# A change to a kernel

A Trainium2 kernel in raw Bass for eight cores. Each change is traced through the code before it is run; then its result is given, and at the end why.

## The inputs

The reference program's inputs, by name, type and shape, before any split over the cores:

~~~text
x: float32 [2, 256, 512]
ctx_2048: float32 [2, 4096, 512]
mask_1xSxS2_ff0: float32 [1, 256, 4096]
L0_xattn_Wq: float32 [512, 2048]
L0_xattn_bq: float32 [2048]
L0_xattn_Wk: float32 [512, 512]
L0_xattn_bk: float32 [512]
L0_xattn_Wv: float32 [512, 512]
L0_xattn_bv: float32 [512]
L0_xattn_Wo: float32 [2048, 512]
L0_xattn_qn_w: float32 [128]
L0_xattn_kn_w: float32 [128]
L0_attn_wq: float32 [512, 512]
L0_attn_wk: float32 [512, 512]
L0_attn_wv: float32 [512, 512]
L0_attn_wo: float32 [512, 512]
L0_attn_lambda_q1: float32 [16]
L0_attn_lambda_k1: float32 [16]
L0_attn_lambda_q2: float32 [16]
L0_attn_lambda_k2: float32 [16]
L0_attn_subln_w: float32 [32]
L0_ffn_w_gate_up: float32 [4096, 512]
L0_ffn_w_proj: float32 [512, 2048]
~~~

## The kernel

This version passes the check below. Parts that the changes do not touch are left out, as marked.

~~~python
from contextlib import ExitStack
import concourse.bass as bass
from concourse import mybir
F32 = mybir.dt.float32
F32R = mybir.dt.float32r
BF16 = mybir.dt.bfloat16
ALU = mybir.AluOpType
ACT = mybir.ActivationFunctionType
AX = mybir.AxisListType
P = 128
BANK = 512
B, S, D = 2, 256, 512
SE = 4096
NH, NKV, HD = 16, 4, 128
GROUP = NH // NKV
DC = D // P
QT = S // P
# ... lines 18 to 21 left out
PARTS = 4
ER = SE // PARTS
ET = ER // P
ECH = ER // BANK
UNITS = NKV * QT
USC = ECH * GROUP
SCORES = UNITS * USC
STEPS = UNITS * ET
# ... lines 30 to 42 left out
class Memory:
# ... lines 44 to 51 left out
    def sb(self, name, shape, dt=F32):
        return self.ctx.enter_context(self.nc.sbuf_tensor(f"{self.tag}_{name}", shape, dt))
    def ps(self, name, shape=(P, BANK), dt=F32):
        return self.ctx.enter_context(self.nc.psum_tensor(f"{self.tag}_{name}", list(shape), dt))
    def sem(self, name):
        self.sems.append(self.nc.alloc_semaphore(f"{self.tag}_{name}"))
        return self.sems[-1]
def f32(ap):
    return ap.bitcast(F32)
def cross_order():
    order = []
# ... lines 63 to 65 left out
        for what, lag in ternary_lag.items():
# ... lines 67 to 76 left out
    def add(part, text):
        for word in text.split():
            order.append((word[0], part, int(word[1:])))
    exponentials = (0, 1, 3, 4)
    for part in range(PARTS):
        last = part == PARTS - 1
        if part == 0:
            add(part, first)
        if part >= 1:
            add(part, "V3")
        add(part, late)
        for n in range(STEPS):
            u, e = n // ET, n % ET
            if n + LEAD < SCORES:
# ... lines 91 to 100 stand in the diff
                v, due = divmod(n - exponentials[r], ET)
                if due == 0 and 1 <= v + 1 < UNITS:
                    order.append(("E", part, (v + 1) * GROUP + r))
            order.append(("W", part, n))
            if e == ET - 1:
# ... lines 106 to 113 stand in the diff
                order.append(("B", part, u + 1))
            ternary(part * STEPS + n)
            if not last:
                add(part + 1, early.get(n, ""))
            else:
                if e == 4 and u >= 1:
                    order.append(("O", part, u - 1))
                if e == 5 and u >= 1:
                    add(part, "b12" if u == UNITS - 1 else "")
                    order.append(("Z", part, u - 1))
# ... lines 124 to 135 stand in the diff
    order = cross_order()
    with ExitStack() as ctx:
        m = Memory(nc, ctx, "x")
        kT_hi = m.sb("kT_hi", [P, NKV, ER], F32R)
        kT_lo = m.sb("kT_lo", [P, NKV, ER], F32R)
        v_hi = m.sb("v_hi", [P, ET, BANK], F32R)
        v_lo = m.sb("v_lo", [P, ET, BANK], F32R)
        pT_hi = m.sb("pT_hi", [P, 2, BANK], F32R)
# ... lines 144 to 150 stand in the diff
        bv_sb = m.sb("bv", [P, NKV])
        nw = m.sb("nw", [P, 2])
        qscale = m.sb("qscale", [P, 2])
# ... lines 154 to 179 left out
        wq_hi, wq_lo = ((a[:, DC:2 * DC, :], b[:, :, BANK:2 * BANK]) for a, b in ((v_hi, kT_hi), (v_lo, kT_lo)))
        bq_sb = mask_sb.rearrange("p t e -> p (t e)")
        x, xn, qb, qn = (o[:, 2 * i:2 * i + 2] for i in range(4))
# ... lines 183 to 188 stand in the diff
        rs = m.sb("rs", [P, NKV])
        max_old = m.sb("max_old", [P, UNITS, GROUP])
        max_mid = m.sb("max_mid", [P, UNITS, GROUP])
# ... lines 192 to 198 stand in the diff
        tabs = m.sb("tabs", [P, 2, BANK], BF16)
        tsign = m.sb("tsign", [P, 2, BANK], BF16)
        tscale = m.sb("tscale", [P, BANK], BF16)
        tdelta = m.sb("tdelta", [P, BANK], BF16)
        tkeep = m.sb("tkeep", [P, BANK], BF16)
# ... lines 204 to 207 left out
        ps_oT = m.ps("ps_oT")
        ps_k = m.ps("ps_k")
        ps_v = m.ps("ps_v")
        ps_turn = m.ps("ps_turn")
# ... lines 212 to 242 left out
        qT_ps = m.sem("qT_ps")
# ... lines 244 to 259 left out
        kn_done = m.sem("kn_done")
        kT_ps = m.sem("kT_ps")
        kT_hi_done = m.sem("kT_hi_done")
        kT_lo_done = m.sem("kT_lo_done")
# ... lines 264 to 267 left out
        scored = m.sem("scored")
        exp_done = m.sem("exp_done")
        pT_ps = m.sem("pT_ps")
        pT_hi_done = m.sem("pT_hi_done")
# ... lines 272 to 279 stand in the diff
        alpha_done = m.sem("alpha_done")
        total_scaled = m.sem("total_scaled")
        total_done = m.sem("total_done")
# ... lines 283 to 290 stand in the diff
        x1_done = m.sem("x1_done")
        d_small_in = m.sem("d_small_in")
# ... lines 293 to 318 left out
        block = ctx.enter_context(nc.Block())
        def heads(a):
# ... lines 321 to 326 stand in the diff
                if tile < PARTS * ET:
                    if tile >= 2:
# ... lines 329 to 331 left out
            def load_queries(n):
                if n < PARTS * UNITS:
                    sp.wait_ge(s_ps, (n - 1) * USC)
# ... lines 335 to 338 left out
            def load_mask(part):
                if part >= 1:
                    sp.wait_ge(scored, part * SCORES)
# ... lines 342 to 351 left out
            def load_output_weights(pair):
                sp.wait_ge(cT_lo_done, PARTS * ET)
# ... lines 354 to 358 left out
            sp.dma_start(bk_sb[:, :], bk.partition_broadcast(P)).then_inc(bk_in, 16)
# ... lines 360 to 365 left out
            def load_query_bias(g):
                cols = slice(g * BANK, (g + 1) * BANK)
                sp.dma_start(bq_sb[:, cols], bq[cols].partition_broadcast(P)).then_inc(bq_in, 16)
# ... lines 369 to 373 left out
            sp.dma_start(bv_sb[:, :], bv).then_inc(bv_in, 16)
# ... lines 375 to 383 left out
            for what, part, i in order:
# ... lines 385 to 393 left out
                elif what == "S" and i % USC == USC - 1:
# ... lines 395 to 397 left out
                    if i == SCORES - 1 and part == PARTS - 1:
                        sp.wait_ge(scored, PARTS * SCORES)
                        sp.dma_start(dw[0], ins["dweights"][0]).then_inc(dw_in[0], 16)
# ... lines 401 to 409 left out
                elif what == "Qg":
                    sp.wait_ge(tr_done, i + 1)
                    sp.dma_start(ternary_dram[i], tr[:, i % 2, :]).then_inc(t_stored[i % 2], 16)
# ... lines 413 to 419 stand in the diff
                    sp.wait_ge(pT_ps, PARTS * STEPS - ET)
                    for k in (1, 2):
                        sp.dma_start(dw[k], ins["dweights"][k]).then_inc(dw_in[k], 16)
# ... lines 423 to 425 left out
        def _(pe):
            turn_free = []
            v_free = []
            def wait_free(free, sem, count):
                for waited in free:
                    pe.wait_ge(*waited)
                free[:] = [(sem, count)]
# ... lines 433 to 448 left out
            for what, part, i in order:
# ... lines 450 to 471 left out
                elif what == "Y":
# ... lines 473 to 480 left out
                    last.then_inc(qT_ps, 1)
                elif what == "K":
# ... lines 483 to 487 left out
                    if part * ET + i >= 1:
                        pe.wait_ge(ssq_done, part * ET + i)
                    project(part * ET + i, ps_k, 0, k_ps)
                elif what == "V":
                    wait_free(v_free, v_lo_done, part * ET + i + 1)
                    project(part * ET + i, ps_v, 1, v_ps)
                elif what == "x":
                    tile = part * ET + i
                    pe.wait_ge(kn_done, tile + 1)
                    wait_free(turn_free, kT_lo_done, tile + 1)
# ... lines 498 to 501 left out
                elif what == "S":
# ... lines 503 to 509 left out
                    if u == 0:
                        pe.wait_ge(kT_lo_done, part * ET + (c + 1) * (ET // ECH))
                    if n >= 2:
                        pe.wait_ge(scored, n - 1)
# ... lines 514 to 518 left out
                elif what == "T":
                    n, u, e = part * STEPS + i, i // ET, i % ET
                    if e == 0:
                        pe.wait_ge(exp_done, (part * UNITS + u + 1) * GROUP)
# ... lines 523 to 530 left out
                elif what == "W":
# ... lines 532 to 534 left out
                    if u == 0:
                        pe.wait_ge(v_lo_done, part * ET + e + 1)
                    if e == 0 and n >= 1:
                        pe.wait_ge(oT_done, part * UNITS + u)
                    for k, (v, w) in enumerate(((v_hi, pT_hi), (v_lo, pT_hi), (v_hi, pT_lo))):
# ... lines 540 to 565 stand in the diff
                    pe.wait_ge(w_lo_done, 2 * DC + (g + 1) * GROUP)
                    if i < QT:
                        pe.wait_ge(ssq_done, PARTS * ET)
# ... lines 569 to 576 left out
                elif what == "b":
                    pe.wait_ge(scored, PARTS * SCORES)
                    for _ in range(i):
                        nc.tensor.matmul(ps_s[1][:, 0:P], ident16[:, :], ident16[:, :], start=True, stop=True)
                elif what == "h":
                    pe.wait_ge(d_xn_done, i + 1)
                    pe.wait_ge(scored, PARTS * SCORES)
                    if i >= 1:
                        pe.wait_ge(d_xT_done, i)
                    for c in range(DC):
                        last = nc.tensor.transpose(ps_s[0][:, c * P:(c + 1) * P], d_xn[:, i, c * P:(c + 1) * P],
                                                   ident[:, :])
                    last.then_inc(d_xT_ps, 1)
# ... lines 590 to 596 stand in the diff
                            last = nc.tensor.matmul(d_ps_q[i][:, j * ROWS:(j + 1) * ROWS],
                                                    dw[0][:, c, a * P:(a + 1) * P], d_xT[:, c, 0:ROWS],
                                                    start=(c == 0), stop=(c == DC - 1))
                    last.then_inc(d_q_ps, 1)
                elif what == "k":
                    pe.wait_ge(d_xT_done, i + 1)
                    pe.wait_ge(dw_in[1], 16)
                    pe.wait_ge(pT_lo_done, PARTS * STEPS)
                    pe.wait_ge(d_qm_done, DC)
                    for a in range(DC):
                        for c in range(DC):
                            last = nc.tensor.matmul(d_ps_k[i][:, a * P:(a + 1) * P], dw[1][:, c, a * P:(a + 1) * P],
                                                    d_xT[:, c, i * P:(i + 1) * P], start=(c == 0), stop=(c == DC - 1))
                    last.then_inc(d_k_ps, 1)
# ... lines 611 to 617 stand in the diff
                    last.then_inc(d_v_ps, 1)
        @block.scalar
        def _(act):
            def split(slot):
                for c in range(DC):
                    act.wait_ge(w_in[slot][c], 16)
                    nc.scalar.copy(w_hi[slot][:, c, :], w_raw[slot][:, c, :]).then_inc(w_hi_done, 1)
            for what, part, i in order:
                if what == "M":
                    split(i)
                elif what == "D":
                    for t in range(QT):
                        act.wait_ge(xT_ps, t + 1)
                        nc.scalar.copy(pT_hi[:, t, :], ps_pT[t][:, :]).then_inc(xT_hi_done, 1)
                elif what == "w":
# ... lines 633 to 635 left out
                    for c in range(DC):
                        nc.scalar.copy(wq_hi[i % 2][:, c, :], wq_raw[(i + 1) % NKV][:, c, :]).then_inc(wq_hi_done, 1)
                elif what == "G":
                    act.wait_ge(qb_done, i + 1)
                    if i >= 2:
                        act.wait_ge(qT_ps, i - 1)
# ... lines 642 to 648 left out
                elif what == "Y":
                    act.wait_ge(qT_ps, i + 1)
# ... lines 651 to 663 left out
                elif what == "V":
                    tile = part * ET + i
                    act.wait_ge(v_ps, tile + 1)
                    if part >= 1:
                        act.wait_ge(pv_done, part * STEPS - ET + i + 1)
                    nc.scalar.copy(v_hi[:, i, :], ps_v[:, :]).then_inc(v_hi_done, 1)
                elif what == "X":
# ... lines 671 to 674 left out
                    nc.scalar.copy(kT_hi[:, :, i * P:(i + 1) * P],
                                   ps_turn[:, :].rearrange("p (g n) -> p g n", g=NKV)).then_inc(kT_hi_done, 1)
                elif what == "E":
                    u, r = i // GROUP, i % GROUP
                    unit = part * UNITS + u
                    act.wait_ge(scored, part * SCORES + u * USC + USC - GROUP + r + 1)
                    if unit >= 2:
                        act.wait_ge(total_done, unit - 1)
                    nc.scalar.activation(p[:, u % 2, r, :], p[:, u % 2, r, :], ACT.Exp,
# ... lines 684 to 694 stand in the diff
                    act.wait_ge(pT_ps, n + 1)
# ... lines 696 to 713 stand in the diff
                        act.wait_ge(tback_done, i - 1)
                    nc.scalar.activation(tabs[:, i % 2, :], tw[:, :], ACT.Abs).then_inc(tabs_done, 1)
# ... lines 716 to 721 stand in the diff
                        act.wait_ge(y_ps, (g - 1) * QT)
                    else:
                        act.wait_ge(v_ps, PARTS * ET)
# ... lines 725 to 736 stand in the diff
                    nc.scalar.activation(lexp, dots, ACT.Exp).then_inc(lexp_done, 1)
                elif what == "h":
                    act.wait_ge(d_xT_ps, i + 1)
                    nc.scalar.copy(d_xT[:, :, i * P:(i + 1) * P], ps_s[0][:, :].rearrange("p (c n) -> p c n", c=DC))\
# ... lines 741 to 749 left out
        def _(dve):
            def split(slot):
                for c in range(DC):
                    dve.wait_ge(w_hi_done, slot * DC + c + 1)
                    nc.vector.tensor_tensor(w_lo[slot][:, c, :], w_raw[slot][:, c, :], f32(w_hi[slot][:, c, :]),
                                            ALU.subtract).then_inc(w_lo_done, 1)
            for what, part, i in order:
# ... lines 757 to 765 left out
                elif what == "N":
                    for t in range(QT):
                        dve.wait_ge(rstd_done, t + 1)
                        nc.vector.tensor_scalar(xn[:, t, :], x[:, t, :], mv[:, t, 0:1], rstd[:, t:t + 1],
                                                ALU.subtract, ALU.mult).then_inc(xn_done, 1)
# ... lines 771 to 775 left out
                elif what == "w":
                    if i >= 2:
                        dve.wait_ge(q_ps, (i - 1) * QT)
                    for c in range(DC):
                        dve.wait_ge(wq_hi_done, i * DC + c + 1)
                        nc.vector.tensor_tensor(wq_lo[i % 2][:, c, :], wq_raw[(i + 1) % NKV][:, c, :],
                                                f32(wq_hi[i % 2][:, c, :]), ALU.subtract).then_inc(wq_lo_done, 1)
                elif what == "G":
# ... lines 784 to 789 left out
                    nc.vector.tensor_tensor(qb[:, slot, :], ps_s[slot][:, :], bq_sb[:, g * BANK:(g + 1) * BANK],
                                            ALU.add).then_inc(qb_done, 1)
                elif what == "Y":
                    if i == 0:
                        dve.wait_ge(nw_in, 32)
                        nc.vector.tensor_tensor(qscale[:, 0:1], nw[:, 0:1], nw[:, 1:2], ALU.mult).then_inc(scale_done, 1)
# ... lines 796 to 808 left out
                elif what == "K":
                    tile = part * ET + i
                    dve.wait_ge(k_ps, tile + 1)
                    if tile >= 1:
                        dve.wait_ge(kn_done, tile)
                    else:
                        dve.wait_ge(bk_in, 16)
                    nc.vector.tensor_tensor(kb[:, :], ps_k[:, :], bk_sb[:, :], ALU.add).then_inc(kb_done, 1)
# ... lines 817 to 830 left out
                elif what == "X":
                    tile = part * ET + i
                    dve.wait_ge(kT_hi_done, tile + 1)
                    nc.vector.tensor_tensor(kT_lo[:, :, i * P:(i + 1) * P],
                                            ps_turn[:, :].rearrange("p (g n) -> p g n", g=NKV),
                                            f32(kT_hi[:, :, i * P:(i + 1) * P]), ALU.subtract).then_inc(kT_lo_done, 1)
                elif what == "S":
                    n, u, c, r = part * SCORES + i, i // USC, i // GROUP % ECH, i % GROUP
                    unit = part * UNITS + u
# ... lines 840 to 846 stand in the diff
                    if unit >= 2 and r == 0:
                        dve.wait_ge(pT_ps, (unit - 2) * ET + (c + 1) * (ET // ECH))
                    if c >= 1:
                        dve.wait_ge(scored, n - GROUP + 1)
                    dve.sem_inc(dve_waited, 1)
                    before, after = (max_old, max_mid) if c == 0 else (max_mid, max_new)
                    nc.vector.tensor_tensor_reduce(
                        out=p[:, u % 2, r, c * BANK:(c + 1) * BANK], in0=ps_s[n % 2][:, :],
# ... lines 855 to 866 stand in the diff
                    dve.wait_ge(pT_hi_done, n + 1)
                    nc.vector.tensor_tensor(pT_lo[:, n % 2, :], ps_pT[n % 2][:, :], f32(pT_hi[:, n % 2, :]),
                                            ALU.subtract).then_inc(pT_lo_done, 1)
# ... lines 870 to 879 left out
                elif what == "P":
                    slot, r = i // GROUP % 2, i % GROUP
# ... lines 882 to 905 stand in the diff
                    dve.wait_ge(tsign_done, PIECES)
                    nc.vector.tensor_reduce(half1, ident[:, :].rearrange("p (j c) -> p j c", c=DH), AX.X, ALU.add)\
                      .then_inc(d_setup, 1)
                    dve.wait_ge(d_setup, 1)
                    nc.vector.tensor_scalar(half, half1, float(DH) ** -0.5, None, ALU.mult).then_inc(d_setup, 1)
# ... lines 911 to 913 left out
                    nc.vector.tensor_tensor(prod, lam[:, 0:4:2, :], lam[:, 1:4:2, :], ALU.mult).then_inc(d_setup, 1)
# ... lines 915 to 917 left out
                    nc.vector.tensor_tensor(ldiff, lexp[:, 1:2], lexp[:, 0:1], ALU.subtract).then_inc(d_setup, 1)
# ... lines 919 to 923 left out
                    nc.vector.tensor_scalar(fold, fold1, factor[:, 0:1], None, ALU.mult).then_inc(d_setup, 1)
                    nc.vector.tensor_scalar(subs, sub, 1.0 - LAMBDA_INIT, None, ALU.mult).then_inc(d_setup, 1)
                elif what == "n":
                    dve.wait_ge(y_ps, UNITS - QT + i + 1)
                    dve.wait_ge(x_again, QT * 16)
                    nc.vector.tensor_tensor(o[:, i, :], ps_y[i][:, :], o[:, QT + i, :], ALU.add).then_inc(x1_done, 1)
# ... lines 930 to 935 left out
                    nc.vector.tensor_scalar(d_xn[:, i, :], o[:, i, :], d_mv[:, i, 0:1], d_rstd[:, i:i + 1],
                                            ALU.subtract, ALU.mult).then_inc(d_xn_done, 1)
                elif what == "m":
                    dve.wait_ge(d_q_ps, i + 1)
                    dve.wait_ge(pT_ps, PARTS * STEPS)
# ... lines 941 to 946 left out
        def _(pool):
            nc.gpsimd.memset(neghalf[:, :], -0.5).then_inc(ready, 1)
            nc.gpsimd.memset(headeps[:, :], HD * 1e-6).then_inc(ready, 1)
            nc.gpsimd.memset(ones[:, :], 1.0).then_inc(ready, 1)
            nc.gpsimd.memset(ident[:, :], 0.0).then_inc(cleared, 1)
            nc.gpsimd.memset(ident16[:, :], 0.0).then_inc(cleared, 1)
            nc.gpsimd.memset(blocks[:, :], 0.0).then_inc(blocks_done, 1)
            pool.wait_ge(cleared, 2)
# ... lines 955 to 970 stand in the diff
                        pool.wait_ge(mv_done, t + 1)
                        nc.gpsimd.tensor_scalar(veps[:, t:t + 1], mv[:, t, 1:2], LN_EPS, None, ALU.add)\
# ... lines 973 to 976 left out
                elif what == "G":
                    slot = i % 2
                    pool.wait_ge(qssq_done, i + 1)
                    nc.gpsimd.tensor_tensor(qvar[:, :], qssq[:, :], headeps[:, 0:GROUP], ALU.add).then_inc(qvar_done, 1)
                    pool.wait_ge(qvar_done, i + 1)
                    nc.gpsimd.tensor_tensor(qrs[:, :], qvar[:, :], neghalf[:, 0:GROUP], ALU.pow).then_inc(qrs_done, 1)
# ... lines 983 to 992 stand in the diff
                    nc.gpsimd.tensor_tensor(var[:, :], ssq[:, :], headeps[:, 0:NKV], ALU.add).then_inc(var_done, 1)
                    pool.wait_ge(var_done, tile + 1)
# ... lines 995 to 997 left out
                        pool.wait_ge(kT_ps, tile)
                    nc.gpsimd.tensor_tensor(heads(kn[:, :]), heads(kb[:, :]), over_heads(rs[:, :]), ALU.mult)\
# ... lines 1000 to 1029 stand in the diff
                      .then_inc(d_veps_done, 1)
                    pool.wait_ge(d_veps_done, i + 1)
                    nc.gpsimd.tensor_tensor(d_rstd[:, i:i + 1], d_veps[:, i:i + 1], neghalf[:, 0:1], ALU.pow)\
# ... lines 1033 to 1039 left out
                elif what == "Qf":
# ... lines 1041 to 1050 left out
                    nc.gpsimd.tensor_tensor(tr[:, i % 2, :], tdelta[:, :], tkeep[:, :], ALU.mult).then_inc(tr_done, 1)
def tail_stage(nc, ident, ident16, neghalf, ones, x1, spare, diff_inputs, dw_o_dram, dw_o_in, ternary_dram, out, stored):
    kT, v, qm, fold, subs = diff_inputs
    with ExitStack() as ctx:
# ... lines 1055 to 1097 left out
        exp_done = m.sem("exp_done")
# ... lines 1099 to 1146 left out
        def _(sp):
            sp.dma_start(dw_o[:, :, :], dw_o_dram).then_inc(dw_o_in, 16)
            for i in range(4):
                n = GU_PIECES // 4
                sp.dma_start(gu[:, i * n:(i + 1) * n].rearrange("p k c n -> p k (c n)"),
                             ternary_dram[i * n:(i + 1) * n].rearrange("k p n -> p k n")).then_inc(gu_in, 16)
            sp.dma_start(pr[:, :].rearrange("p k c n -> p k (c n)"),
                         ternary_dram[GU_PIECES:PIECES].rearrange("k p n -> p k n")).then_inc(pr_in, 16)
# ... lines 1155 to 1158 left out
        def _(dve):
# ... lines 1160 to 1163 left out
            def turning(n):
                dve.wait_ge(exp_done, n + 1)
                nc.vector.reciprocal(rsum[:, 2 * n:2 * n + 2], sums[:, 2 * n:2 * n + 2]).then_inc(rsum_done, 1)
                dve.wait_ge(rsum_done, n + 1)
                nc.vector.tensor_tensor(turn[:, 2 * n:2 * n + 2, :], fold[:, :].unsqueeze(1)
                                        .to_broadcast([P, 2, ROWS]), rsum[:, 2 * n:2 * n + 2].unsqueeze(2)
                                        .to_broadcast([P, 2, ROWS]), ALU.mult).then_inc(turn_done, 1)
# ... lines 1171 to 1207 left out
            turned = ps_zT[:, 0:DC * ROWS].rearrange("p (c n) -> p c n", c=DC)
# ... lines 1209 to 1256 left out
        def _(act):
# ... lines 1258 to 1288 left out
            def gate(n):
                act.wait_ge(g_ps, n + 1)
                nc.scalar.activation(en[:, n, :], ps_g[n], ACT.Exp, scale=-1.0).then_inc(en_done, 1)
            def parts(n):
                act.wait_ge(h_done, n + 1)
                nc.scalar.copy(hb[0][:, n, :], h[:, n, :]).then_inc(hb_done[0], 1)
                nc.scalar.activation(hsq[:, n, :], h[:, n, :], ACT.Square).then_inc(hsq_done, 1)
                act.wait_ge(hr_done, n + 1)
                nc.scalar.copy(hb[1][:, n, :], hr[:, n, :]).then_inc(hb_done[1], 1)
# ... lines 1298 to 1302 left out
        def _(pe):
            def score(n):
                a = n * 2 // HC
                if n >= 3:
                    pe.wait_ge(exp_done, n - 2)
# ... lines 1308 to 1313 left out
            def transpose(n):
                pe.wait_ge(turn_done, n + 1)
                if n >= 2:
                    pe.wait_ge(cT_done, n - 1)
                for j in range(2):
                    for t in range(QT):
                        k = (j * QT + t) * ROWS
                        last = nc.tensor.matmul(ps_c[n % 2][:, k:k + ROWS], e[:, 2 * n + j, t * P:(t + 1) * P],
                                                turn[:, 2 * n + j, :], start=True, stop=True)
                last.then_inc(cT_ps, 1)
# ... lines 1324 to 1346 left out
            pe.wait_ge(exp_done, PAIRS)
# ... lines 1348 to 1411 left out
def perceiver_layer(nc, ins, out):
    with ExitStack() as ctx:
        m = Memory(nc, ctx, "all")
        ident = m.sb("ident", [P, P])
# ... lines 1416 to 1423 left out
        dw = [mask_sb[:, :, :].rearrange("p t e -> p (t e)")]
        dw += [p[:, 0, i:i + 2, :].rearrange("p r e -> p (r e)") for i in (0, 2)]
        dw = [a.rearrange("p (c n) -> p c n", c=DC) for a in dw]
        dw_in = [m.sem(f"dw_in{i}") for i in range(4)]
        d_qm = p[:, 1, 0:2, :].rearrange("p r e -> p (r e)").rearrange("p (c j n) -> p c j n", c=DC, j=2 * HC)
        d_kT, d_v = (p[:, 1, i, :].rearrange("p (a b) -> p a b", a=a) for i, a in ((2, DC), (3, QT)))
        fold, subs = tw[:, 0:ROWS], tw[:, ROWS:ROWS + 1]
        diff_inputs = (d_kT, d_v, d_qm, fold, subs)
# ... lines 1432 to 1439 stand in the diff
    ins = {name: nc.dram_tensor(f"in_{name}", shape, F32, kind="ExternalInput").ap() for name, shape in shapes.items()}
    out = nc.dram_tensor("out", (ROWS, D), F32, kind="ExternalOutput").ap()
# ... lines 1442 to 1484 left out
~~~

## The check

Each version is built for the chip and then run in the instruction-level simulator with its race detector on. The run must end, and the outputs must be finite and agree with the reference within bounds. A version can fail by a data race, a semaphore race, a deadlock, NaN or inf, wrong values, a read of memory that it has not written, or a refusal by the build. The simulator fills memory that was never written with NaN and refuses most reads of bytes that still belong to an earlier tile.

## Change 1, to the kernel above

~~~diff
--- before.py
+++ after.py
@@ -91,10 +91,6 @@
                 order.append(("S", part, n + LEAD))
             if n + 2 < STEPS:
                 order.append(("T", part, n + 2))
-            if e == (1 if last else 4) and u >= 1:
-                order.append(("j", part, u - 1))
-            if last and e == 4 and u >= 1:
-                order.append(("y", part, u - 1))
             if not last and n in turned_keys:
                 order.append(("x", part + 1, turned_keys[n]))
             for r in range(GROUP):
@@ -106,8 +102,20 @@
                 order.append(("U", part, u))
             if n + 2 < STEPS:
                 order.append(("H", part, n + 2))
-            if e == (1 if last else 4) and u >= 1:
+            if e == 0 and part >= 1:
+                order.append(("a", part, u))
+            if e == 3 and part >= 1:
+                order.append(("R", part, u))
+            if e == (1 if last else 2) and u >= 1 and part >= 1:
                 order.append(("J", part, u - 1))
+            if e == 1 and last:
+                order.append(("r", part, u))
+            if e == 2 and last:
+                order.append(("g", part, u))
+            if e == 5 and last:
+                order.append(("t", part, u))
+            if e == 6 and part >= 1:
+                order.append(("F", part, u))
             if e == 6 and u + 1 < UNITS:
                 order.append(("A", part, u + 1))
             if e == 7 and u + 1 < UNITS:
@@ -124,12 +132,12 @@
                 add(part, {STEPS - 5: "c0", STEPS - 1: "n0"}.get(n, ""))
                 if n in output_weights:
                     order.append(("P", part, output_weights.index(n)))
-        if not last:
-            add(part, "j7 J7")
-    add(PARTS - 1, "b10 j7 J7 b8 h0 b14 q0 y7 O7 q1 Z7 m0 m1 k0 n1 h1 v0 k1 v1")
+        if 1 <= part and not last:
+            add(part, "J7")
+    add(PARTS - 1, "b10 J7 b8 h0 b14 O7 Z7 q0 q1 m0 m1 k0 n1 h1 v0 k1 v1")
     return order
 def cross_attention_stage(nc, ident, ident16, neghalf, headeps, ones, p, mask_sb, o, tw, ins, q_dram, ternary_dram,
-                          dw, dw_in, diff_inputs):
+                          factor_dram, dw, dw_in, diff_inputs):
     d_kT, d_v, d_qm, fold, subs = diff_inputs
     x_dram, context, mask, Wq, bq, Wkv, bk, bv, Wo, ffn_w = (
         ins[n] for n in ("x", "context", "mask", "Wq", "bq", "Wkv", "bk", "bv", "Wo", "ffn_w"))
@@ -144,7 +152,7 @@
         pT_lo = m.sb("pT_lo", [P, 2, BANK], F32R)
         q = m.sb("q", [P, 2, 2, BANK], F32R)
         oT = m.sb("oT", [P, BANK])
-        oN = m.sb("oN", [P, BANK])
+        alphaB = m.sb("alphaB", [P, BANK])
         w_hi = [m.sb(f"w_hi{i}", [P, DC, BANK], F32R) for i in range(2)]
         w_lo = [m.sb(f"w_lo{i}", [P, DC, BANK], F32R) for i in range(2)]
         bk_sb = m.sb("bk", [P, BANK])
@@ -183,6 +191,7 @@
         wo_raw = c_in
         oF_hi, oF_lo = cT_hi[:, 0].rearrange("p c n -> p (c n)"), cT_lo[:, 0].rearrange("p c n -> p (c n)")
         kb = m.sb("kb", [P, BANK])
+        rB = kb
         kn = m.sb("kn", [P, BANK])
         ssq = m.sb("ssq", [P, NKV])
         var = m.sb("var", [P, NKV])
@@ -192,7 +201,6 @@
         max_new = m.sb("max_new", [P, UNITS, GROUP])
         total = m.sb("total", [P, UNITS, GROUP])
         rtotal = m.sb("rtotal", [P, UNITS, GROUP])
-        beta = m.sb("beta", [P, UNITS, GROUP])
         part_sum = m.sb("part_sum", [P, 2, GROUP])
         diff = m.sb("diff", [P, 2, GROUP])
         alpha = m.sb("alpha", [P, 2, GROUP])
@@ -272,8 +280,11 @@
         pT_lo_done = m.sem("pT_lo_done")
         pv_done = m.sem("pv_done")
         oT_done = m.sem("oT_done")
-        oN_ps = m.sem("oN_ps")
-        oN_done = m.sem("oN_done")
+        alpha_stored = [m.sem(f"alpha_stored{i}") for i in range(2)]
+        alphaB_in = m.sem("alphaB_in")
+        rtotal_stored = [m.sem(f"rtotal_stored{i}") for i in range(2)]
+        rB_in = m.sem("rB_in")
+        o_summed = m.sem("o_summed")
         init_done = m.sem("init_done")
         diff_done = m.sem("diff_done")
         max_kept = m.sem("max_kept")
@@ -283,8 +294,6 @@
         o_scaled = m.sem("o_scaled")
         joined = m.sem("joined")
         rtotal_done = m.sem("rtotal_done")
-        beta_done = m.sem("beta_done")
-        oF_ps = m.sem("oF_ps")
         oF_hi_done = m.sem("oF_hi_done")
         oF_lo_done = m.sem("oF_lo_done")
         y_ps = m.sem("y_ps")
@@ -321,6 +330,10 @@
             return a.rearrange("p (h d) -> p h d", d=HD)
         def over_heads(a):
             return a.unsqueeze(2).to_broadcast([P, GROUP, HD])
+        def by_head(a):
+            return a.rearrange("p (h q) -> p h q", h=GROUP)
+        def turned(a):
+            return a.rearrange("p (q h) -> p h q", h=GROUP)
         @block.sync
         def _(sp):
             def load_context(tile):
@@ -413,7 +426,7 @@
                 elif what == "P" and i % 2 == 1 and i + 1 < NH:
                     load_output_weights((i + 1) // 2)
                 elif what == "O" and i == 2 * QT - 1:
-                    sp.wait_ge(oF_ps, 2 * QT)
+                    sp.wait_ge(oF_lo_done, 2 * QT)
                     for t in range(QT):
                         sp.dma_start(o[:, QT + t, :], x_dram[t]).then_inc(x_again, 16)
                 elif what == "T" and part == PARTS - 1 and i == STEPS - ET - 1:
@@ -540,26 +553,11 @@
                         last = nc.tensor.matmul(ps_oT[:, :], v[:, e, g * HD:(g + 1) * HD], w[:, n % 2, :],
                                                 start=(e == 0 and k == 0), stop=(e == ET - 1 and k == 2))
                     last.then_inc(pv_done, 1)
-                elif what == "j":
-                    unit = part * UNITS + i
-                    pe.wait_ge(oT_done, unit + 1)
-                    wait_free(turn_free, oN_done, unit + 1)
-                    for r in range(GROUP):
-                        last = nc.tensor.transpose(ps_turn[:, r * P:(r + 1) * P], oT[:, r * P:(r + 1) * P],
-                                                   ident[:, :])
-                    last.then_inc(oN_ps, 1)
                 elif what == "Qc":
                     pe.wait_ge(tabs_done, i + 1)
                     wait_free(v_free, tscale_done, i + 1)
                     nc.tensor.matmul(ps_v[:, :], blocks[:, :], tabs[:, i % 2, :], start=True, stop=True)\
                       .then_inc(tsum_ps, 1)
-                elif what == "y":
-                    pe.wait_ge(joined, part * UNITS + i + 1)
-                    wait_free(turn_free, oF_lo_done, i + 1)
-                    for r in range(GROUP):
-                        last = nc.tensor.transpose(ps_turn[:, r * P:(r + 1) * P], o[:, i, r * HD:(r + 1) * HD],
-                                                   ident[:, :])
-                    last.then_inc(oF_ps, 1)
                 elif what == "Z":
                     g, t = i // QT, i % QT
                     pe.wait_ge(oF_lo_done, i + 1)
@@ -590,7 +588,7 @@
                 elif what == "q":
                     pe.wait_ge(d_xT_done, 1)
                     pe.wait_ge(dw_in[0], 16)
-                    pe.wait_ge(oT_done, PARTS * UNITS)
+                    pe.wait_ge(o_summed, UNITS)
                     for j in range(2):
                         a = 2 * i + j
                         for c in range(DC):
@@ -611,7 +609,7 @@
                 elif what == "v":
                     pe.wait_ge(d_xT_done, i + 1)
                     pe.wait_ge(dw_in[2], 16)
-                    pe.wait_ge(oF_lo_done, UNITS)
+                    pe.wait_ge(kT_lo_done, PARTS * ET)
                     for c in range(DC):
                         last = nc.tensor.matmul(d_ps_v[i][:, :], d_xT[:, c, i * P:(i + 1) * P], dw[2][:, c, :],
                                                 start=(c == 0), stop=(c == DC - 1))
@@ -684,11 +682,15 @@
                                          bias=max_new[:, u, r:r + 1], scale=-1.0,
                                          accum_out=part_sum[:, u % 2, r:r + 1]).then_inc(exp_done, 1)
                 elif what == "B":
-                    unit = part * UNITS + i
-                    act.wait_ge(diff_done, unit + 1)
-                    if unit >= 2:
-                        act.wait_ge(o_scaled, unit - 1)
-                    nc.scalar.activation(alpha[:, unit % 2, :], diff[:, unit % 2, :], ACT.Exp).then_inc(alpha_done, 1)
+                    if part == 0:
+                        act.wait_ge(scored, (i + 1) * USC)
+                    else:
+                        k = (part - 1) * UNITS + i
+                        act.wait_ge(diff_done, k + 1)
+                        if k >= 2:
+                            act.wait_ge(alpha_stored[k % 2], k // 2 * 16)
+                            act.wait_ge(total_scaled, k - 1)
+                        nc.scalar.activation(alpha[:, k % 2, :], diff[:, k % 2, :], ACT.Exp).then_inc(alpha_done, 1)
                     nc.scalar.copy(max_old[:, i, :], max_new[:, i, :]).then_inc(max_kept, 1)
                 elif what == "H":
                     n = part * STEPS + i
@@ -696,18 +698,16 @@
                     if n >= 2:
                         act.wait_ge(pv_done, n - 1)
                     nc.scalar.copy(pT_hi[:, n % 2, :], ps_pT[n % 2][:, :]).then_inc(pT_hi_done, 1)
-                elif what == "U":
-                    unit = part * UNITS + i
-                    act.wait_ge(pv_done, (unit + 1) * ET)
-                    if unit >= 1:
-                        act.wait_ge(oN_ps, unit)
+                elif what == "U" and part == 0:
+                    act.wait_ge(pv_done, (i + 1) * ET)
+                    act.wait_ge(qT_ps, UNITS)
+                    nc.scalar.copy(o[:, i, :], ps_oT[:, :]).then_inc(oT_done, 1)
+                elif what == "U" and (part < PARTS - 1 or i < UNITS - 1):
+                    k = (part - 1) * UNITS + i
+                    act.wait_ge(pv_done, (part * UNITS + i + 1) * ET)
+                    if k >= 1:
+                        act.wait_ge(joined, k)
                     nc.scalar.copy(oT[:, :], ps_oT[:, :]).then_inc(oT_done, 1)
-                elif what == "J" and part < PARTS - 1:
-                    unit = part * UNITS + i
-                    act.wait_ge(oN_ps, unit + 1)
-                    if unit >= 1:
-                        act.wait_ge(joined, unit)
-                    nc.scalar.copy(oN[:, :], ps_turn[:, :]).then_inc(oN_done, 1)
                 elif what == "Qb":
                     act.wait_ge(tw_in, (i + 1) * 16)
                     if i >= 2:
@@ -716,6 +716,28 @@
                     if i >= 2:
                         act.wait_ge(tkept_done, i - 1)
                     nc.scalar.activation(tsign[:, i % 2, :], tw[:, :], ACT.Sign).then_inc(tsign_done, 1)
+                elif what == "a":
+                    k = (part - 1) * UNITS + i
+                    act.wait_ge(alpha_done, k + 1)
+                    nc.scalar.dma_start(factor_dram[k % 2], alpha[:, k % 2, :]).then_inc(alpha_stored[k % 2], 16)
+                elif what == "R":
+                    k = (part - 1) * UNITS + i
+                    act.wait_ge(alpha_stored[k % 2], (k // 2 + 1) * 16)
+                    if k >= 1:
+                        act.wait_ge(o_scaled, k)
+                    nc.scalar.dma_start(alphaB[:, :], factor_dram[k % 2].rearrange("q h -> (q h)").partition_broadcast(P))\
+                      .then_inc(alphaB_in, 16)
+                elif what == "g":
+                    act.wait_ge(rtotal_done, i + 1)
+                    nc.scalar.dma_start(factor_dram[2 + i % 2], rtotal[:, i, :]).then_inc(rtotal_stored[i % 2], 16)
+                elif what == "t":
+                    act.wait_ge(rtotal_stored[i % 2], (i // 2 + 1) * 16)
+                    if i >= 1:
+                        act.wait_ge(joined, (PARTS - 2) * UNITS + i)
+                    else:
+                        act.wait_ge(kn_done, PARTS * ET)
+                    nc.scalar.dma_start(rB[:, :], factor_dram[2 + i % 2].rearrange("q h -> (q h)").partition_broadcast(P))\
+                      .then_inc(rB_in, 16)
                 elif what == "P":
                     g, r = i // GROUP, i % GROUP
                     if g >= 2:
@@ -725,12 +747,12 @@
                     act.wait_ge(wo_in, (i // 2 + 1) * 16)
                     nc.scalar.copy(w_hi[g % 2][:, r, :], wo_raw[:, i % 2, :]).then_inc(w_hi_done, 1)
                 elif what == "O":
-                    act.wait_ge(oF_ps, i + 1)
+                    act.wait_ge(joined, (part - 1) * UNITS + i + 1)
                     if i >= 1:
                         act.wait_ge(y_ps, i)
                     if i == 0:
                         act.wait_ge(bv_in, 16)
-                    nc.scalar.activation(oF_hi[:, :], ps_turn[:, :], ACT.Identity,
+                    nc.scalar.activation(oF_hi[:, :], o[:, i, :], ACT.Identity,
                                          bias=bv_sb[:, i // QT:i // QT + 1]).then_inc(oF_hi_done, 1)
                 elif what == "c":
                     act.wait_ge(d_setup, 5)
@@ -840,7 +862,7 @@
                     dve.wait_ge(s_ps, n + 1)
                     if i == 0:
                         dve.wait_ge(mask_in, (part + 1) * QT * 16)
-                        dve.wait_ge(init_done, 3)
+                        dve.wait_ge(init_done, 1)
                         dve.wait_ge(wq_lo_done, NKV * DC)
                         if part >= 1:
                             dve.wait_ge(max_kept, part * UNITS)
@@ -855,12 +877,12 @@
                         in1=mask_sb[:, u % QT, c * BANK:(c + 1) * BANK], scale=-1.0,
                         scalar=before[:, u, r:r + 1], op0=ALU.add, op1=ALU.min,
                         accum_out=after[:, u, r:r + 1]).then_inc(scored, 1)
-                elif what == "A":
-                    unit = part * UNITS + i
-                    dve.wait_ge(scored, (unit + 1) * USC)
-                    if unit >= 2:
-                        dve.wait_ge(alpha_done, unit - 1)
-                    nc.vector.tensor_tensor(diff[:, unit % 2, :], max_new[:, i, :], max_old[:, i, :], ALU.subtract)\
+                elif what == "A" and part >= 1:
+                    k = (part - 1) * UNITS + i
+                    dve.wait_ge(scored, (part * UNITS + i + 1) * USC)
+                    if k >= 2:
+                        dve.wait_ge(alpha_done, k - 1)
+                    nc.vector.tensor_tensor(diff[:, k % 2, :], max_new[:, i, :], max_old[:, i, :], ALU.subtract)\
                       .then_inc(diff_done, 1)
                 elif what == "H":
                     n = part * STEPS + i
@@ -882,24 +904,27 @@
                     dve.wait_ge(w_hi_done, 2 * DC + i + 1)
                     nc.vector.tensor_tensor(w_lo[slot][:, r, :], wo_raw[:, i % 2, :], f32(w_hi[slot][:, r, :]),
                                             ALU.subtract).then_inc(w_lo_done, 1)
-                elif what == "U" and part == PARTS - 1:
+                elif what == "r":
                     dve.wait_ge(total_done, part * UNITS + i + 1)
                     nc.vector.reciprocal(rtotal[:, i, :], total[:, i, :]).then_inc(rtotal_done, 1)
                 elif what == "J" and part == PARTS - 1:
-                    unit = part * UNITS + i
-                    dve.wait_ge(rtotal_done, i + 1)
-                    dve.wait_ge(oN_ps, unit + 1)
-                    dve.wait_ge(joined, unit)
-                    nc.vector.tensor_tensor(heads(oN[:, :]), heads(ps_turn[:, :]), over_heads(rtotal[:, i, :]),
-                                            ALU.mult).then_inc(oN_done, 1)
-                    dve.wait_ge(oN_done, unit + 1)
-                    dve.wait_ge(o_scaled, unit + 1)
-                    nc.vector.tensor_tensor(o[:, i, :], o[:, i, :], oN[:, :], ALU.add).then_inc(joined, 1)
+                    k = (part - 1) * UNITS + i
+                    dve.wait_ge(o_scaled, k + 1)
+                    if i < UNITS - 1:
+                        dve.wait_ge(oT_done, part * UNITS + i + 1)
+                        nc.vector.tensor_tensor(o[:, i, :], oT[:, :], o[:, i, :], ALU.add).then_inc(o_summed, 1)
+                    else:
+                        dve.wait_ge(pv_done, PARTS * STEPS)
+                        nc.vector.tensor_tensor(o[:, i, :], ps_oT[:, :], o[:, i, :], ALU.add).then_inc(o_summed, 1)
+                    dve.wait_ge(o_summed, i + 1)
+                    dve.wait_ge(rB_in, (i + 1) * 16)
+                    nc.vector.tensor_tensor(by_head(o[:, i, :]), by_head(o[:, i, :]), turned(rB[:, :]), ALU.mult)\
+                      .then_inc(joined, 1)
                 elif what == "O":
                     dve.wait_ge(oF_hi_done, i + 1)
                     if i == 0:
                         dve.wait_ge(bv_in, 16)
-                    nc.vector.scalar_tensor_tensor(oF_lo[:, :], ps_turn[:, :], bv_sb[:, i // QT:i // QT + 1],
+                    nc.vector.scalar_tensor_tensor(oF_lo[:, :], o[:, i, :], bv_sb[:, i // QT:i // QT + 1],
                                                    f32(oF_hi[:, :]), ALU.add, ALU.subtract).then_inc(oF_lo_done, 1)
                 elif what == "c":
                     dve.wait_ge(scored, PARTS * SCORES)
@@ -955,16 +980,15 @@
             for a in (ident, ident16):
                 nc.gpsimd.affine_select(out=a[:, :], in_=a[:, :], compare_op=ALU.not_equal, fill=1.0, base=0,
                                         pattern=[[-1, P]], channel_multiplier=1).then_inc(ready, 1)
-            nc.gpsimd.memset(total[:, :, :], 0.0).then_inc(init_done, 1)
             nc.gpsimd.memset(max_old[:, :, :], HUGE).then_inc(init_done, 1)
             pool.wait_ge(blocks_done, 1)
-            pool.wait_ge(init_done, 2)
+            pool.wait_ge(init_done, 1)
             for half in range(2):
                 nc.gpsimd.memset(blocks[half * QG:(half + 1) * QG, half * QG:(half + 1) * QG], 1.0)\
                   .then_inc(blocks_done, 1)
             pool.wait_ge(blocks_done, 3)
             pool.wait_ge(ready, 5)
-            pool.wait_ge(init_done, 2)
+            pool.wait_ge(init_done, 1)
             for what, part, i in order:
                 if what == "L":
                     for t in range(QT):
@@ -983,10 +1007,6 @@
                     pool.wait_ge(qrs_done, i + 1)
                     nc.gpsimd.tensor_tensor(heads(qn[:, slot, :]), heads(qb[:, slot, :]), over_heads(qrs[:, :]),
                                             ALU.mult).then_inc(qn_done, 1)
-                elif what == "I":
-                    pool.wait_ge(qT_ps, UNITS)
-                    nc.gpsimd.memset(o[:, :, :], 0.0).then_inc(init_done, 1)
-                    pool.wait_ge(init_done, 3)
                 elif what == "K":
                     tile = part * ET + i
                     pool.wait_ge(ssq_done, tile + 1)
@@ -1000,30 +1020,30 @@
                       .then_inc(kn_done, 1)
                 elif what == "B":
                     unit = part * UNITS + i
-                    pool.wait_ge(alpha_done, unit + 1)
-                    nc.gpsimd.tensor_tensor(total[:, i, :], total[:, i, :], alpha[:, unit % 2, :], ALU.mult)\
+                    if part == 0:
+                        pool.wait_ge(exp_done, (unit + 1) * GROUP)
+                        nc.gpsimd.tensor_copy(total[:, i, :], part_sum[:, i % 2, :]).then_inc(total_done, 1)
+                        continue
+                    k = (part - 1) * UNITS + i
+                    pool.wait_ge(alpha_done, k + 1)
+                    nc.gpsimd.tensor_tensor(total[:, i, :], total[:, i, :], alpha[:, k % 2, :], ALU.mult)\
                       .then_inc(total_scaled, 1)
-                    pool.wait_ge(total_scaled, unit + 1)
+                    pool.wait_ge(total_scaled, k + 1)
                     pool.wait_ge(exp_done, (unit + 1) * GROUP)
                     nc.gpsimd.tensor_tensor(total[:, i, :], total[:, i, :], part_sum[:, i % 2, :], ALU.add)\
                       .then_inc(total_done, 1)
-                elif what == "U" and part == PARTS - 1:
-                    unit = part * UNITS + i
-                    pool.wait_ge(alpha_done, unit + 1)
-                    pool.wait_ge(rtotal_done, i + 1)
-                    nc.gpsimd.tensor_tensor(beta[:, i, :], alpha[:, unit % 2, :], rtotal[:, i, :], ALU.mult)\
-                      .then_inc(beta_done, 1)
-                    pool.wait_ge(beta_done, i + 1)
-                    nc.gpsimd.tensor_tensor(heads(o[:, i, :]), heads(o[:, i, :]), over_heads(beta[:, i, :]), ALU.mult)\
+                elif what == "F":
+                    k = (part - 1) * UNITS + i
+                    pool.wait_ge(alphaB_in, (k + 1) * 16)
+                    if part == 1:
+                        pool.wait_ge(oT_done, i + 1)
+                    nc.gpsimd.tensor_tensor(by_head(o[:, i, :]), by_head(o[:, i, :]), turned(alphaB[:, :]), ALU.mult)\
                       .then_inc(o_scaled, 1)
                 elif what == "J" and part < PARTS - 1:
-                    unit = part * UNITS + i
-                    pool.wait_ge(alpha_done, unit + 1)
-                    nc.gpsimd.tensor_tensor(heads(o[:, i, :]), heads(o[:, i, :]), over_heads(alpha[:, unit % 2, :]),
-                                            ALU.mult).then_inc(o_scaled, 1)
-                    pool.wait_ge(o_scaled, unit + 1)
-                    pool.wait_ge(oN_done, unit + 1)
-                    nc.gpsimd.tensor_tensor(o[:, i, :], o[:, i, :], oN[:, :], ALU.add).then_inc(joined, 1)
+                    k = (part - 1) * UNITS + i
+                    pool.wait_ge(o_scaled, k + 1)
+                    pool.wait_ge(oT_done, part * UNITS + i + 1)
+                    nc.gpsimd.tensor_tensor(o[:, i, :], o[:, i, :], oT[:, :], ALU.add).then_inc(joined, 1)
                 elif what == "n":
                     pool.wait_ge(d_mv_done, i + 1)
                     nc.gpsimd.tensor_scalar(d_veps[:, i:i + 1], d_mv[:, i, 1:2], LN_EPS, None, ALU.add)\
@@ -1432,8 +1452,9 @@
         stored = m.sem("stored")
         q_dram = nc.dram_tensor("q_dram", (UNITS, 2, P, BANK), F32, kind="Internal").ap()
         ternary_dram = nc.dram_tensor("ternary_dram", (PIECES, P, BANK), BF16, kind="Internal").ap()
+        factor_dram = nc.dram_tensor("factor_dram", (4, P, GROUP), F32, kind="Internal").ap()
         cross_attention_stage(nc, ident, ident16, neghalf, headeps, ones, p, mask_sb, o, tw, ins, q_dram,
-                              ternary_dram, dw, dw_in[0:3], diff_inputs)
+                              ternary_dram, factor_dram, dw, dw_in[0:3], diff_inputs)
         tail_stage(nc, ident, ident16, neghalf, ones, o[:, 0:QT], p[:, 0], diff_inputs, ins["dweights"][3], dw_in[3],
                    ternary_dram, out, stored)
 def build_program(nc, shapes):
~~~

### Trace

1. Hunks in order.
 - Order list: "j", "y" go; "J" stays only for part >= 1; "a", "R", "F" come for part >= 1 and "r", "g", "t" for the last part. The tail order moves Z7 before q0 and q1.
 - Buffers: `oN` and `beta` go, `alphaB` comes (2 KiB per partition each for `oN` and `alphaB`), `rB = kb`, and DRAM `factor_dram` (4, P, GROUP).
 - Semaphores: four go, seven come (`alpha_stored` x2, `alphaB_in`, `rtotal_stored` x2, `rB_in`, `o_summed`).
 - SP: the x reload waits `oF_lo_done`.
 - PE: the "j" and "y" transposes into `ps_turn` go; "q" waits `o_summed`, "v" waits `kT_lo_done`.
 - ACT: "B", "U", "O" are reworked; four DMA branches come.
 - DVE: "S", "A", "r", "J", "O" change. Pool: memsets of `total` and `o` go; "B", "F", "J" change.

2. Layout. `ps_oT` holds head dims on partitions and (head, query) on the free axis. Previously it was turned to query rows, then turned back by "y". Now `o` stays unturned. Factors are [query, head]; `factor_dram` flattened is q*4+h, and `turned` reads it as h, q with steps 1 and 4. `by_head(o)` has the same [128, 4, 128] shape. "O" then adds `bv_sb` per partition to the same layout that `ps_turn` held. The values agree: o = part 0, then o*alpha + oT, then times 1/total.

3. Who initialises `o` and `total`? Part 0 "U" writes `o[:, i, :]` after `act.wait_ge(qT_ps, UNITS)`, which retires x, xn, qb and qn in the same bytes. Part 0 Pool "B" writes `total` by `tensor_copy` after `exp_done` (unit+1)*4. Both precede any read: F in part 1 waits `oT_done` i+1. `init_done` now reaches 1, and every printed wait asks for 1. This closes.

4. Counts of `oT_done`. It rises 8 per part for parts 0 to 2 and 7 in the last, so 31. PE "W" at e == 0 asks part*8+u, at most 31. The former wait for 32 in "q" is replaced by `o_summed` 8. DVE J for i = 7 does not wait for 32 but `pv_done` PARTS*STEPS and reads `ps_oT` directly; "q" after that waits `o_summed`. No starved wait.

5. Alpha, k = (part-1)*8+i. DVE A(k) waits `alpha_done` k-1; B(k) waits `alpha_stored[k%2]` k//2*16. For k = 2 that is 16, the store of k = 0; for k = 23 it is 176, eleven stores of odd k (1 to 21). `total_scaled` k-1 covers Pool's read of k-2. In part 0, B waits `scored` (i+1)*USC before copying `max_new`, and E(i) stands before B(i) on ACT, a strict FIFO engine in the Trainium skill's TensorE page.

6. Could a(k) overwrite `factor_dram[k%2]` while R(k-2) still reads it? "a" only waits `alpha_done`. R(k-1), earlier on ACT, waits `o_scaled` k-1, which is F(k-2); F(k-2) waited `alphaB_in` (k-1)*16. The read has landed, so this is closed. R(k) itself waits the store's full (k//2+1)*16; the skill's DMA page makes the full multiple of 16 the sign that data landed. Only one R is in flight, since R(k) waits `o_scaled` k.

7. `rB` is `kb`. t(0) waits `kn_done` PARTS*ET, so the last `kn` product has read `kb`; `ssq` precedes it through `rs`. t(i) waits `joined` 16+i, the multiply that read `rB` for i-1. g(i) writes `factor_dram[2+i%2]` after t(i-1) waited J(i-2), which waited `rB_in` (i-1)*16. For i = 7 the chain is the same. Whether hidden scratch shares `kb` is left out.

8. `joined` has two writers: Pool to 16, then DVE. Can DVE's 17th come before Pool's 16th? DVE J(0) waits `oT_done` 25; that U has k = 16 and waits `joined` 16, reachable only by Pool's increments. So Pool is finished first.

9. `oT` reuse. U(k) waits `joined` k, so J(k-1) has read `oT`. F(k) in part 2 reads `o[i]` that J(i) of part 1 wrote: U(k-1), earlier on ACT than R(k), waited `joined` k-1 = 7+i >= i+1. For i = 0 that is 7 >= 1. F and J on Pool work on the same partitions, and J waits `o_scaled` before reading.

10. Deadlock by hand in the last part, unit i: ACT t(i-1) at e = 5 waits J(i-2), placed at e = 1 of unit i-1. DVE J(i-1) at e = 1 of unit i waits F (e = 6), U (e = 7) and t, all earlier in the order. U(i-1) waits `pv_done`, whose H copies were issued two steps ahead, before J. At the end: J7, then h0 needs n0, which needs `y_ps` 7 from Z6; O7 needs `joined` 24; Z7, then q0. Every wait points backwards.

11. Lost waits. O0 writes `oF_hi` in `cT_hi`; formerly `oF_ps` proved the projections done. Now `joined` 17 follows `oT_done` 25 and `pv_done`, and matmuls complete in program order, per the Trainium skill's TensorE page; K and V for the last part precede those matmuls because S waits `kT_lo_done` and W waits `v_lo_done`. O(i) waits `y_ps` i as before. "v" waits `kT_lo_done`, the last printed `ps_turn` reader, and Z7 before it already waited `oF_lo_done` 8. The x reload into o[2:4] waits `oF_lo_done` 4; DVE "O" follows `oF_hi_done`, so both readers are finished.

12. Legality: Pool touches only SBUF; DVE J7 has one PSUM tensor input, the limit per the skill's PSUM page. DMA operands are SBUF and DRAM. `alphaB` replaces `oN` byte for byte. Net semaphores rise by three; the total cannot be formed. Reuse of the new order letters in left-out handlers cannot be settled.

13. Weighing: no printed fault is found. The riskiest new access is the `rB` broadcast into `kb`, closed for t(0) by `act.wait_ge(kn_done, PARTS * ET)` and for the rest by `joined`. The forecast is a pass, with the residual risk in unseen aliases of `kb` or reused letters.

Verdict before the run: it passes the check (chance of passing: 82 in 100).

### Result

The version passed the check. It also gave the right result on a Trainium2 chip.

## Why change 1 passed

A near version deadlocked:

~~~text
DeadlockException: Deadlock detected!
simulate(): machine quiescent with 26 timeline(s) still parked — deadlock:
  core 0 I-10525: parked on SemWait { wait: SyncWait { sync_type: semaphore, id: 185, ant_name: Some("x_init_done"), wait_mode: sem_ge_imm, wait_value: Some(2), wait_reg: None }, receive_overhead_ns: 35 }
  core 0 I-5754: parked on SemWait { wait: SyncWait { sync_type: semaphore, id: 164, ant_name: Some("x_kT_ps"), wait_mode: sem_ge_imm, wait_value: Some(1), wait_reg: None }, receive_overhead_ns: 8 }
[cut]
~~~

From that version to this one:

~~~diff
--- before.py
+++ after.py
@@ -983,5 +983,5 @@
             nc.gpsimd.memset(max_old[:, :, :], HUGE).then_inc(init_done, 1)
             pool.wait_ge(blocks_done, 1)
-            pool.wait_ge(init_done, 2)
+            pool.wait_ge(init_done, 1)
             for half in range(2):
                 nc.gpsimd.memset(blocks[half * QG:(half + 1) * QG, half * QG:(half + 1) * QG], 1.0)\
@@ -989,5 +989,5 @@
             pool.wait_ge(blocks_done, 3)
             pool.wait_ge(ready, 5)
-            pool.wait_ge(init_done, 2)
+            pool.wait_ge(init_done, 1)
             for what, part, i in order:
                 if what == "L":
~~~

The easiest break is the count of `init_done`. The old code raised it three times: the memset of `total`, the memset of `max_old`, and the later memset of `o`. The change removes the first and third, so only `nc.gpsimd.memset(max_old[:, :, :], HUGE).then_inc(init_done, 1)` remains and the semaphore stops at 1. Both Pool waits now read `pool.wait_ge(init_done, 1)`, and the DVE scoring wait reads `dve.wait_ge(init_done, 1)`.

The near version differs only in the two Pool waits, which still asked for 2. Its message shows `x_init_done` with `wait_value: Some(2)`; only those two Pool waits ask for 2, and Pool parks at the first of them. Pool then never enters its order loop, so `kn` is never made. The first "x" transpose waits `kn_done`, so `kT_ps` stays at 0 and the second printed timeline parks on it at 1. The rule comes from the code: a wait must not exceed the increments that can precede it.

Dropping the memsets leaves no unwritten read. Part 0 "U" writes `o` with `nc.scalar.copy(o[:, i, :], ps_oT[:, :])` after `act.wait_ge(qT_ps, UNITS)`. Pool "F" in part 1 waits `oT_done` i + 1. Part 0 "B" fills `total` by `tensor_copy` after `exp_done`.

The trace in hindsight. The forecast was right. Step 3 decided it: it counted `init_done` up to 1, matched every printed wait, and named the new first writers of `o` and `total`. The recounts hold: `oT_done` 31 in step 4, eleven odd stores giving 176 in step 5, `joined` 16 from Pool in step 8 and 24 for O7 in step 10. The riskiest place named, `rB` in `kb`, is also closed, though it is not where the near version failed. The result settles, for the simulator's check, the doubts on left-out users of `kb`, on left-out handlers for the new letters, and on the semaphore total. Steps 7 and 12 had left these open. The separate chip run gave the right result.

To carry over. When a change removes initial memsets, recount the increments left on their semaphore against every wait on it, on each engine, and name the new first writer of each buffer before its first read.
